# Rework of the start-up and tail schedule of the fp32-split bottleneck kernel: weight transposes, unit splits, last-unit operands and final stores

A Trainium2 kernel in raw Bass, reviewed for correctness before it was run.

## The reference

~~~python
import numpy as np
import jax
import jax.numpy as jnp
def _softmax(x, axis=-1):
    return jax.nn.softmax(x, axis=axis)
def _gelu(x):
    return jax.nn.gelu(x, approximate=True)
def _silu(x):
    return jax.nn.silu(x)
def _sigmoid(x):
    return jax.nn.sigmoid(x)
def _layernorm(x, axis=-1, eps=1e-5):
    m = jnp.mean(x, axis=axis, keepdims=True)
    v = jnp.var(x, axis=axis, keepdims=True)
    return (x - m) / jnp.sqrt(v + eps)
def _scatter_add(tgt, idx, src, axis=0):
    return tgt.at[idx].add(src)
def _segment_sum(src, seg, n):
    return jax.ops.segment_sum(src, seg, n)
kernel_name = 'mk_conv_seq_d1_conv_nchw1024_ef418f'
def setup_inputs(seed: int = 0):
    np.random.seed(seed)
    _w = jnp.asarray
    def _rec_inputs():
        import jax
        import jax.numpy as jnp
        _gk = jax.random.key(seed)
        x = -0.0002091 + 1 * jax.random.normal(jax.random.fold_in(_gk, 1), (128, 1024, 14, 14), jnp.float32)
        return x
    x = _rec_inputs()
    def _L0_conv_setup():
        import jax, jax.numpy as jnp
        import numpy as np
        from jax import lax
        T = 8
        def _dwconv_t(z, w, b):
            k = w.shape[2]
            p = (k - 1) // 2
            out = lax.conv_general_dilated(z, w, window_strides=(1, 1), padding=[(p, p), (0, 0)], feature_group_count=z.shape[1], dimension_numbers=('NCHW', 'OIHW', 'NCHW'))
            return out + b[None, :, None, None]
        key = jax.random.key(seed)
        ks = jax.random.split(key, 13)
        C, IC, H, W, B = (1024, 512, 14, 14, 16)
        s = lambda k, shp, scale: jax.random.normal(k, shp, dtype=jnp.float32) * scale
        return {'x': s(ks[0], (B * T, C, H, W), 1.0), 'w1': s(ks[1], (IC, C, 1, 1), 0.03), 'b1': s(ks[2], (IC,), 0.02), 'wb1': s(ks[3], (IC, 1, 1, 1), 0.3), 'bb1': s(ks[4], (IC,), 0.02), 'wb2': s(ks[5], (IC, 1, 3, 1), 0.3), 'bb2': s(ks[6], (IC,), 0.02), 'wb3': s(ks[7], (IC, 1, 5, 1), 0.3), 'bb3': s(ks[8], (IC,), 0.02), 'wb4': s(ks[9], (IC, 1, 7, 1), 0.3), 'bb4': s(ks[10], (IC,), 0.02), 'w2': s(ks[11], (C, IC, 1, 1), 0.03), 'b2': s(ks[12], (C,), 0.02)}
    _L0_conv_all = _L0_conv_setup()
    _L0_conv_in = {k: v for k, v in _L0_conv_all.items() if k in ('w1', 'b1', 'wb1', 'bb1', 'wb2', 'bb2', 'wb3', 'bb3', 'wb4', 'bb4', 'w2', 'b2', )}
    del _L0_conv_all
    return {
        "x": x,
        "L0_conv_w1": _L0_conv_in["w1"],
        "L0_conv_b1": _L0_conv_in["b1"],
        "L0_conv_wb1": _L0_conv_in["wb1"],
        "L0_conv_bb1": _L0_conv_in["bb1"],
        "L0_conv_wb2": _L0_conv_in["wb2"],
        "L0_conv_bb2": _L0_conv_in["bb2"],
        "L0_conv_wb3": _L0_conv_in["wb3"],
        "L0_conv_bb3": _L0_conv_in["bb3"],
        "L0_conv_wb4": _L0_conv_in["wb4"],
        "L0_conv_bb4": _L0_conv_in["bb4"],
        "L0_conv_w2": _L0_conv_in["w2"],
        "L0_conv_b2": _L0_conv_in["b2"],
    }
def reference(x, L0_conv_w1, L0_conv_b1, L0_conv_wb1, L0_conv_bb1, L0_conv_wb2, L0_conv_bb2, L0_conv_wb3, L0_conv_bb3, L0_conv_wb4, L0_conv_bb4, L0_conv_w2, L0_conv_b2):
    import jax
    import jax.numpy as jnp
    def _L0_conv_ref(x, w1, b1, wb1, bb1, wb2, bb2, wb3, bb3, wb4, bb4, w2, b2):
        import jax, jax.numpy as jnp
        import numpy as np
        from jax import lax
        T = 8
        def _dwconv_t(z, w, b):
            k = w.shape[2]
            p = (k - 1) // 2
            out = lax.conv_general_dilated(z, w, window_strides=(1, 1), padding=[(p, p), (0, 0)], feature_group_count=z.shape[1], dimension_numbers=('NCHW', 'OIHW', 'NCHW'))
            return out + b[None, :, None, None]
        BT, C, H, W = x.shape
        B = BT // T
        IC = w1.shape[0]
        y = jnp.einsum('nchw,oc->nohw', x, w1[:, :, 0, 0]) + b1[None, :, None, None]
        z = y.reshape(B, T, IC, H, W).transpose(0, 3, 4, 2, 1).reshape(B * H * W, IC, T, 1)
        out = _dwconv_t(z, wb1, bb1) + _dwconv_t(z, wb2, bb2) + _dwconv_t(z, wb3, bb3) + _dwconv_t(z, wb4, bb4)
        out = out.reshape(B, H, W, IC, T).transpose(0, 4, 3, 1, 2).reshape(BT, IC, H, W)
        out = jnp.einsum('nihw,oi->nohw', out, w2[:, :, 0, 0]) + b2[None, :, None, None]
        return x + out
    def _gn(v, G=32, eps=1e-5):
        B_, C_, H_, W_ = v.shape
        g = v.reshape(B_, G, C_ // G, H_, W_)
        m = jnp.mean(g, axis=(2, 3, 4), keepdims=True)
        s = jnp.var(g, axis=(2, 3, 4), keepdims=True)
        return ((g - m) / jnp.sqrt(s + eps)).reshape(v.shape)
    def _ln_c(v, eps=1e-6):
        m = jnp.mean(v, axis=1, keepdims=True)
        s = jnp.var(v, axis=1, keepdims=True)
        return (v - m) / jnp.sqrt(s + eps)
    def _ln_t(v, eps=1e-5):
        m = jnp.mean(v, axis=-1, keepdims=True)
        s = jnp.var(v, axis=-1, keepdims=True)
        return (v - m) / jnp.sqrt(s + eps)
    def _to_tokens(v):
        B_, C_, H_, W_ = v.shape
        return v.reshape(B_, C_, H_ * W_).transpose(0, 2, 1)
    def _from_tokens(t, like):
        B_, C_, H_, W_ = like.shape
        return t.transpose(0, 2, 1).reshape(B_, C_, H_, W_)
    x = _L0_conv_ref(x, L0_conv_w1, L0_conv_b1, L0_conv_wb1, L0_conv_bb1, L0_conv_wb2, L0_conv_bb2, L0_conv_wb3, L0_conv_bb3, L0_conv_wb4, L0_conv_bb4, L0_conv_w2, L0_conv_b2)
    return x
_drawn_inputs = setup_inputs
def setup_inputs(seed=0):
    import zlib
    import numpy as np
    out = dict(_drawn_inputs(seed))
    spreads = {}
    factors = {'L0_conv_b1': 4.876,
     'L0_conv_bb1': 5.318,
     'L0_conv_bb2': 4.973,
     'L0_conv_bb3': 5.279,
     'L0_conv_bb4': 5.004,
     'L0_conv_b2': 3.561}
    for name, (base, spread) in spreads.items():
        noise = np.random.default_rng([zlib.crc32(name.encode()), seed]).standard_normal(out[name].shape)
        drawn = base * np.exp(spread * noise) if base else spread * noise
        out[name] = jnp.asarray(drawn.astype(out[name].dtype))
    for name, factor in factors.items():
        out[name] = (out[name] * factor).astype(out[name].dtype)
    return out
~~~

## The kernel before

This version passed the check below.

~~~python
from contextlib import ExitStack
import concourse.bass as bass
from concourse import mybir
P = 128
def bottleneck_kernel(nc, x, w1, b1, wb1, bb1, wb2, bb2, wb3, bb3, wb4, bb4, w2, b2, out):
    f32, f32r = mybir.dt.float32, mybir.dt.float32r
    ALU, ACT = mybir.AluOpType, mybir.ActivationFunctionType
    ds = bass.ds
    T = 8
    FRAMES, C, H, W = x.shape
    HID = w1.shape[0]
    HW = H * W
    CLIPS = FRAMES // T
    KB = C // P
    MB = HID // P
    PARTS = 4
    QUARTER = HW // PARTS
    COLS = T * QUARTER
    UNITS = CLIPS * PARTS
    PAIRS = KB // 2
    TAPS = wb4.shape[2]
    MID = TAPS // 2
    SIDE_TAPS = [MID + d for n in range(1, MID + 1) for d in (-n, n)]
    NT = 1 + len(SIDE_TAPS)
    WG = 8
    x_v = x.rearrange("(b t) (p k) h w -> b p t k (h w)", t=T, k=KB)
    out_v = out.rearrange("(b t) (p k) h w -> b p t k (h w)", t=T, k=KB)
    w1_v = w1.rearrange("(p m) c a b -> p m (c a b)", m=MB)
    w2_v = w2.rearrange("(p k) i a b -> p k (i a b)", k=KB)
    ctx = ExitStack()
    with ctx:
        def sb(name, shape, dt=f32):
            return ctx.enter_context(nc.sbuf_tensor(name, shape, dt))
        def sem(name):
            return ctx.enter_context(nc.semaphore(name))
        clips = sb("clips", [P, 2, T, KB, HW])
        w1_hi = sb("w1_hi", [P, KB, MB, P], f32r)
        w1_lo = sb("w1_lo", [P, KB, MB, P], f32r)
        w2_hi = sb("w2_hi", [P, MB, KB, P], f32r)
        w2_lo = sb("w2_lo", [P, MB, KB, P], f32r)
        x_hi = sb("x_hi", [P, KB, COLS], f32r)
        x_lo = sb("x_lo", [P, KB, COLS], f32r)
        d_hi = sb("d_hi", [P, MB, COLS], f32r)
        d_lo = sb("d_lo", [P, MB, COLS], f32r)
        yd = sb("yd", [P, MB + 1, COLS])
        b1_t = sb("b1_t", [P, MB])
        b2_t = sb("b2_t", [P, KB])
        tap1 = sb("tap1", [P, MB, wb1.shape[2]])
        tap2 = sb("tap2", [P, MB, wb2.shape[2]])
        tap3 = sb("tap3", [P, MB, wb3.shape[2]])
        taps = sb("taps", [P, MB, TAPS])
        bbs = sb("bbs", [P, 4, MB])
        bias = sb("bias", [P, MB])
        stage = clips[:, 1, :, :, :].rearrange("p t k s -> p (t k s)")
        w1_raw = stage[:, 0:MB * C].rearrange("p (m c) -> p m c", m=MB)
        w2_raw = stage[:, MB * C:MB * C + KB * HID].rearrange("p (k i) -> p k i", k=KB)
        ident = stage[:, MB * C + KB * HID:MB * C + KB * HID + P]
        y_ps = [ctx.enter_context(nc.psum_tensor(f"y_ps{m}", [P, 512], f32)) for m in range(MB)]
        o_ps = [ctx.enter_context(nc.psum_tensor(f"o_ps{n}", [P, 512], f32)) for n in range(4)]
        OB = len(o_ps)
        w1_loaded = [sem(f"w1_loaded{m}") for m in range(MB)]
        w2_loaded = sem("w2_loaded")
        params_loaded = sem("params_loaded")
        x_loaded = [sem(f"x_loaded{j}") for j in range(PAIRS)]
        out_stored = [sem(f"out_stored{j}") for j in range(PAIRS)]
        pool_step = sem("pool_step")
        ident_ready = sem("ident_ready")
        params_ready = sem("params_ready")
        w_transposed = sem("w_transposed")
        w_hi_ready = sem("w_hi_ready")
        x_hi_ready = sem("x_hi_ready")
        x_lo_ready = sem("x_lo_ready")
        x_pair_used = sem("x_pair_used")
        y_done = sem("y_done")
        y_copied = sem("y_copied")
        tap_done = sem("tap_done")
        d_hi_ready = sem("d_hi_ready")
        d_lo_ready = sem("d_lo_ready")
        o_done = sem("o_done")
        o_read = sem("o_read")
        def group_of(g):
            if g < WG:
                k = g
                return [w1_raw[:, m, k::KB] for m in range(MB)], w1_hi[:, k, :, :], w1_lo[:, k, :, :]
            j, half = divmod(g - WG, 2)
            ks = range(half * 4, half * 4 + 4)
            return ([w2_raw[:, k, j::MB] for k in ks], w2_hi[:, j, half * 4:half * 4 + 4, :],
                    w2_lo[:, j, half * 4:half * 4 + 4, :])
        def unit_x(v, k0, k1):
            slot, part = (v // PARTS) % 2, v % PARTS
            if isinstance(v, int):
                a = clips[:, slot, :, k0:k1, part * QUARTER:(part + 1) * QUARTER]
            else:
                a = clips[:, ds(slot, 1), :, k0:k1, ds(part * QUARTER, QUARTER)]
                a = a.rearrange("p o t k s -> p (o t) k s")
            return a.rearrange("p t k s -> p k t s")
        block = ctx.enter_context(nc.Block())
        @block.sync
        def _(sp):
            for m in range(MB):
                sp.dma_start(w1_raw[:, m, :], w1_v[:, m, :]).then_inc(w1_loaded[m], 16)
            for j in range(PAIRS):
                sp.dma_start(clips[:, 0, :, 2 * j:2 * j + 2, :],
                             x_v[0, :, :, 2 * j:2 * j + 2, :]).then_inc(x_loaded[j], 16)
            sp.dma_start(w2_raw, w2_v).then_inc(w2_loaded, 16)
            sp.wait_ge(w_transposed, 2 * WG)
            for j in range(PAIRS):
                sp.dma_start(clips[:, 1, :, 2 * j:2 * j + 2, :],
                             x_v[1, :, :, 2 * j:2 * j + 2, :]).then_inc(x_loaded[j], 16)
            def store(b, j):
                sp.wait_ge(o_read, 2 * WG + KB * (PARTS - 1) + 2 * (j + 1) + KB * PARTS * b)
                if isinstance(b, int):
                    dst, src = out_v[b], clips[:, b % 2, :, 2 * j:2 * j + 2, :]
                    dst = dst[:, :, 2 * j:2 * j + 2, :]
                else:
                    dst = out_v[ds(b, 1), :, :, 2 * j:2 * j + 2, :].rearrange("o p t k s -> (o p) t k s")
                    src = clips[:, ds(b % 2, 1), :, 2 * j:2 * j + 2, :].rearrange("p o t k s -> p (o t) k s")
                sp.dma_start(dst, src).then_inc(out_stored[j], 16)
            with sp.Fori(0, CLIPS - 2) as b:
                for j in range(PAIRS):
                    store(b, j)
                for j in range(PAIRS):
                    sp.wait_ge(out_stored[j], 16 * b + 16)
                    sp.dma_start(
                        clips[:, ds(b % 2, 1), :, 2 * j:2 * j + 2, :].rearrange("p o t k s -> p (o t) k s"),
                        x_v[ds(b + 2, 1), :, :, 2 * j:2 * j + 2, :].rearrange("o p t k s -> (o p) t k s"),
                    ).then_inc(x_loaded[j], 16)
            for b in (CLIPS - 2, CLIPS - 1):
                for j in range(PAIRS):
                    store(b, j)
            for j in range(PAIRS):
                sp.wait_ge(out_stored[j], 16 * CLIPS)
        @block.gpsimd
        def _(pool):
            nc.gpsimd.memset(ident, 0.0).then_inc(pool_step, 1)
            pool.wait_ge(pool_step, 1)
            nc.gpsimd.affine_select(out=ident, in_=ident, compare_op=ALU.not_equal, fill=1.0, base=0,
                                    pattern=[[-1, P]], channel_multiplier=1).then_inc(ident_ready, 1)
            pool.wait_ge(params_loaded, 16 * 10)
            n = 1
            for t in (tap3, tap2, tap1):
                half = t.shape[2] // 2
                mid = taps[:, :, MID - half:MID + half + 1]
                nc.gpsimd.tensor_tensor(mid, mid, t[:, :, :], ALU.add).then_inc(pool_step, 1)
                n += 1
                pool.wait_ge(pool_step, n)
            nc.gpsimd.tensor_tensor(bias[:, :], bbs[:, 0, :], bbs[:, 1, :], ALU.add).then_inc(pool_step, 1)
            pool.wait_ge(pool_step, n + 1)
            nc.gpsimd.tensor_tensor(bias[:, :], bias[:, :], bbs[:, 2, :], ALU.add).then_inc(pool_step, 1)
            pool.wait_ge(pool_step, n + 2)
            nc.gpsimd.tensor_tensor(bias[:, :], bias[:, :], bbs[:, 3, :], ALU.add).then_inc(params_ready, 1)
        @block.tensor
        def _(pe):
            def transpose_group(g):
                if g == 0:
                    pe.wait_ge(ident_ready, 1)
                if g == WG:
                    pe.wait_ge(w2_loaded, 16)
                if g >= OB:
                    pe.wait_ge(o_read, g - OB + 1)
                blocks, _, _ = group_of(g)
                for n, w in enumerate(blocks):
                    if g == 0:
                        pe.wait_ge(w1_loaded[n], 16)
                    last = nc.tensor.transpose(o_ps[g % OB][:, n * P:(n + 1) * P], w, ident)
                last.then_inc(w_transposed, 1)
            def conv1(v, first=False):
                for k in range(KB):
                    if first:
                        pe.wait_ge(o_read, k + 1)
                    if k % 2 == 0:
                        pe.wait_ge(x_lo_ready, PAIRS * v + (k // 2 + 1))
                    for m in range(MB):
                        if k == 0 and not first:
                            pe.wait_ge(y_copied, MB * v + (m + 1 - MB))
                        hi, lo = w1_hi[:, k, m, :], w1_lo[:, k, m, :]
                        y = y_ps[m][:, 0:COLS]
                        nc.tensor.matmul(y, hi, x_hi[:, k, :], start=(k == 0), stop=False)
                        nc.tensor.matmul(y, hi, x_lo[:, k, :], start=False, stop=False)
                        last = nc.tensor.matmul(y, lo, x_hi[:, k, :], start=False, stop=(k == KB - 1))
                        if k == KB - 1:
                            last.then_inc(y_done, 1)
                        elif k % 2 == 1 and m == MB - 1:
                            last.then_inc(x_pair_used, 1)
            def conv2(v):
                pe.wait_ge(d_lo_ready, MB * v + MB)
                for k in range(KB):
                    pe.wait_ge(o_read, 2 * WG + k + 1 - OB + KB * v)
                    o = o_ps[k % OB][:, 0:COLS]
                    for j in range(MB):
                        hi, lo = w2_hi[:, j, k, :], w2_lo[:, j, k, :]
                        nc.tensor.matmul(o, hi, d_hi[:, j, :], start=(j == 0), stop=False)
                        nc.tensor.matmul(o, hi, d_lo[:, j, :], start=False, stop=False)
                        last = nc.tensor.matmul(o, lo, d_hi[:, j, :], start=False, stop=(j == MB - 1))
                    last.then_inc(o_done, 1)
            for g in range(WG):
                transpose_group(g)
            conv1(0, first=True)
            for g in range(WG, 2 * WG):
                transpose_group(g)
            pe.wait_ge(o_read, 2 * WG)
            with pe.Fori(0, UNITS - 1) as u:
                conv1(u + 1)
                conv2(u)
            conv2(UNITS - 1)
        @block.scalar
        def _(act):
            for dst, src in ((taps[:, :, :], wb4), (tap3[:, :, :], wb3), (tap2[:, :, :], wb2),
                             (tap1[:, :, :], wb1)):
                act.dma_start(dst, src.rearrange("(p m) a t b -> p m (a t b)", m=MB)).then_inc(params_loaded, 16)
            for dst, src in ((bbs[:, 0, :], bb1), (bbs[:, 1, :], bb2), (bbs[:, 2, :], bb3),
                             (bbs[:, 3, :], bb4), (b1_t[:, :], b1), (b2_t[:, :], b2)):
                act.dma_start(dst, src.rearrange("(p m) -> p m", p=P)).then_inc(params_loaded, 16)
            def weights_hi(g):
                act.wait_ge(w_transposed, g + 1)
                _, hi, _ = group_of(g)
                src = o_ps[g % OB][:, :].rearrange("p (n c) -> p n c", c=P)
                nc.scalar.activation(hi, src, ACT.Copy).then_inc(w_hi_ready, 1)
            def split_x(v, j, first=False):
                act.wait_ge(x_loaded[j], 16 * (v // PARTS) + 16)
                if not first:
                    if j < PAIRS - 1:
                        act.wait_ge(x_pair_used, (PAIRS - 1) * v + (j + 1 - (PAIRS - 1)))
                    else:
                        act.wait_ge(y_done, MB * v)
                dst = x_hi[:, 2 * j:2 * j + 2, :].rearrange("p k (t s) -> p k t s", t=T)
                nc.scalar.activation(dst, unit_x(v, 2 * j, 2 * j + 2), ACT.Copy).then_inc(x_hi_ready, 1)
            def copy_y(v, m, first=False):
                act.wait_ge(y_done, MB * v + (m + 1))
                if not first:
                    act.wait_ge(d_lo_ready, MB * v)
                nc.scalar.activation(yd[:, m, :], y_ps[m][:, 0:COLS], ACT.Identity,
                                     bias=b1_t[:, m:m + 1]).then_inc(y_copied, 1)
            def split_d(v, m, first=False):
                act.wait_ge(tap_done, NT * MB * v + NT * (m + 1))
                if not first and m == 0:
                    act.wait_ge(o_done, KB * v)
                nc.scalar.activation(d_hi[:, m, :], yd[:, (m - 1) % (MB + 1), :], ACT.Copy).then_inc(d_hi_ready, 1)
            for g in range(WG):
                weights_hi(g)
            for j in range(PAIRS):
                split_x(0, j, first=True)
            for g in range(WG, 2 * WG):
                weights_hi(g)
            for j in range(PAIRS):
                split_x(1, j)
            act.wait_ge(params_ready, 1)
            for m in range(MB):
                copy_y(0, m, first=True)
            def beside(u, first=False, x_too=True):
                for m in range(MB):
                    split_d(u, m, first)
                if x_too:
                    for j in range(PAIRS - 1):
                        split_x(u + 2, j)
                for m in range(MB):
                    copy_y(u + 1, m)
                if x_too:
                    split_x(u + 2, PAIRS - 1)
            beside(0, first=True)
            with act.Fori(1, UNITS - 2) as u:
                beside(u)
            beside(UNITS - 2, x_too=False)
            for m in range(MB):
                split_d(UNITS - 1, m)
        @block.vector
        def _(dve):
            def weights_lo(g):
                dve.wait_ge(w_hi_ready, g + 1)
                _, hi, lo = group_of(g)
                src = o_ps[g % OB][:, :].rearrange("p (n c) -> p n c", c=P)
                nc.vector.tensor_tensor(lo, src, hi.bitcast(f32), ALU.subtract).then_inc(o_read, 1)
            def split_x(v, j):
                dve.wait_ge(x_hi_ready, PAIRS * v + (j + 1))
                hi = x_hi[:, 2 * j:2 * j + 2, :].bitcast(f32).rearrange("p k (t s) -> p k t s", t=T)
                lo = x_lo[:, 2 * j:2 * j + 2, :].rearrange("p k (t s) -> p k t s", t=T)
                nc.vector.tensor_tensor(lo, unit_x(v, 2 * j, 2 * j + 2), hi, ALU.subtract).then_inc(x_lo_ready, 1)
            def depthwise(v, m):
                dve.wait_ge(y_copied, MB * v + (m + 1))
                if m > 0:
                    dve.wait_ge(tap_done, NT * MB * v + NT * m)
                d, y = yd[:, (m - 1) % (MB + 1), :], yd[:, m, :]
                nc.vector.tensor_scalar(d, y, taps[:, m, MID:MID + 1], bias[:, m:m + 1],
                                        ALU.mult, ALU.add).then_inc(tap_done, 1)
                for n, tap in enumerate(SIDE_TAPS):
                    shift = (tap - MID) * QUARTER
                    to = slice(max(0, -shift), COLS - max(0, shift))
                    of = slice(max(0, shift), COLS - max(0, -shift))
                    dve.wait_ge(tap_done, NT * MB * v + (NT * m + n + 1))
                    nc.vector.scalar_tensor_tensor(d[:, to], y[:, of], taps[:, m, tap:tap + 1], d[:, to],
                                                   ALU.mult, ALU.add).then_inc(tap_done, 1)
            def split_d(v, m):
                dve.wait_ge(d_hi_ready, MB * v + (m + 1))
                nc.vector.tensor_tensor(d_lo[:, m, :], yd[:, (m - 1) % (MB + 1), :],
                                        d_hi[:, m, :].bitcast(f32), ALU.subtract).then_inc(d_lo_ready, 1)
            def add_out(v, k):
                dve.wait_ge(o_done, KB * v + (k + 1))
                xs = unit_x(v, k, k + 1).rearrange("p k t s -> p (k t) s")
                o = o_ps[k % OB][:, 0:COLS].rearrange("p (t s) -> p t s", t=T)
                nc.vector.scalar_tensor_tensor(xs, o, b2_t[:, k:k + 1], xs, ALU.add, ALU.add).then_inc(o_read, 1)
            for g in range(WG):
                weights_lo(g)
            for j in range(PAIRS):
                split_x(0, j)
            for g in range(WG, 2 * WG):
                weights_lo(g)
            for j in range(PAIRS):
                split_x(1, j)
            dve.wait_ge(params_ready, 1)
            for m in range(MB):
                depthwise(0, m)
            def beside(u, x_too=True):
                for m in range(MB):
                    split_d(u, m)
                if x_too:
                    for j in range(PAIRS - 1):
                        split_x(u + 2, j)
                for m in range(MB):
                    depthwise(u + 1, m)
                    for k in range(2 * m, 2 * m + 2):
                        add_out(u, k)
                    if m == 0 and x_too:
                        split_x(u + 2, PAIRS - 1)
            with dve.Fori(0, UNITS - 2) as u:
                beside(u)
            beside(UNITS - 2, x_too=False)
            for m in range(MB):
                split_d(UNITS - 1, m)
            for k in range(KB):
                add_out(UNITS - 1, k)
_INS = ['x', 'L0_conv_w1', 'L0_conv_b1', 'L0_conv_wb1', 'L0_conv_bb1', 'L0_conv_wb2', 'L0_conv_bb2',
        'L0_conv_wb3', 'L0_conv_bb3', 'L0_conv_wb4', 'L0_conv_bb4', 'L0_conv_w2', 'L0_conv_b2']
def kernel(**inputs):
    import numpy as _np
    import concourse.bacc as _bacc
    from concourse import mybir as _mybir
    from concourse.bass_utils import run_bass_kernel_spmd as _run
    nc = _bacc.Bacc("TRN2", target_bir_lowering=False, num_devices=1)
    arrays, args = {}, []
    for name in _INS:
        a = _np.ascontiguousarray(inputs[name])
        arrays[f"in_{name}_dram"] = a
        args.append(nc.dram_tensor(f"in_{name}_dram", a.shape, _mybir.dt.from_np(a.dtype), kind="ExternalInput").ap())
    shape = inputs['x'].shape
    out = nc.dram_tensor("out_dram", shape, _mybir.dt.float32, kind="ExternalOutput").ap()
    bottleneck_kernel(nc, *args, out)
    r = _run(nc, [arrays], core_ids=[0])
    return r.results[0]["out_dram"]
~~~

## The change

The change shortens the serial start and end of the pipeline. The w2 transposes are spread between the k steps of unit 1's first convolution, and the Scalar and Vector prologues are interleaved to match. conv2 now waits for its operand one hidden block at a time. The last unit writes its split operand into the idle front halves of `x_hi` and `x_lo`, so it need not wait for the previous conv2, and the last clip's final pair is stored one k block at a time.

~~~diff
--- before.py
+++ after.py
@@ -77,8 +77,9 @@
         d_hi_ready = sem("d_hi_ready")
         d_lo_ready = sem("d_lo_ready")
         o_done = sem("o_done")
         o_read = sem("o_read")
+        last_hi, last_lo = x_hi[:, 0:MB, :], x_lo[:, 0:MB, :]
         def group_of(g):
             if g < WG:
                 k = g
                 return [w1_raw[:, m, k::KB] for m in range(MB)], w1_hi[:, k, :, :], w1_lo[:, k, :, :]
@@ -125,12 +126,16 @@
                         clips[:, ds(b % 2, 1), :, 2 * j:2 * j + 2, :].rearrange("p o t k s -> p (o t) k s"),
                         x_v[ds(b + 2, 1), :, :, 2 * j:2 * j + 2, :].rearrange("o p t k s -> (o p) t k s"),
                     ).then_inc(x_loaded[j], 16)
             for b in (CLIPS - 2, CLIPS - 1):
-                for j in range(PAIRS):
+                for j in range(PAIRS if b < CLIPS - 1 else PAIRS - 1):
                     store(b, j)
+            for k in (KB - 2, KB - 1):
+                sp.wait_ge(o_read, 2 * WG + KB * (UNITS - 1) + k + 1)
+                sp.dma_start(out_v[CLIPS - 1][:, :, k, :],
+                             clips[:, (CLIPS - 1) % 2, :, k, :]).then_inc(out_stored[PAIRS - 1], 16)
             for j in range(PAIRS):
-                sp.wait_ge(out_stored[j], 16 * CLIPS)
+                sp.wait_ge(out_stored[j], 16 * CLIPS + (16 if j == PAIRS - 1 else 0))
         @block.gpsimd
         def _(pool):
             nc.gpsimd.memset(ident, 0.0).then_inc(pool_step, 1)
             pool.wait_ge(pool_step, 1)
@@ -163,9 +168,9 @@
                     if g == 0:
                         pe.wait_ge(w1_loaded[n], 16)
                     last = nc.tensor.transpose(o_ps[g % OB][:, n * P:(n + 1) * P], w, ident)
                 last.then_inc(w_transposed, 1)
-            def conv1(v, first=False):
+            def conv1(v, first=False, then=lambda k: None):
                 for k in range(KB):
                     if first:
                         pe.wait_ge(o_read, k + 1)
                     if k % 2 == 0:
@@ -181,29 +186,32 @@
                         if k == KB - 1:
                             last.then_inc(y_done, 1)
                         elif k % 2 == 1 and m == MB - 1:
                             last.then_inc(x_pair_used, 1)
-            def conv2(v):
-                pe.wait_ge(d_lo_ready, MB * v + MB)
+                    then(k)
+            def conv2(v, d_hi=d_hi, d_lo=d_lo):
                 for k in range(KB):
                     pe.wait_ge(o_read, 2 * WG + k + 1 - OB + KB * v)
                     o = o_ps[k % OB][:, 0:COLS]
                     for j in range(MB):
+                        if k == 0:
+                            pe.wait_ge(d_lo_ready, MB * v + (j + 1))
                         hi, lo = w2_hi[:, j, k, :], w2_lo[:, j, k, :]
                         nc.tensor.matmul(o, hi, d_hi[:, j, :], start=(j == 0), stop=False)
                         nc.tensor.matmul(o, hi, d_lo[:, j, :], start=False, stop=False)
                         last = nc.tensor.matmul(o, lo, d_hi[:, j, :], start=False, stop=(j == MB - 1))
                     last.then_inc(o_done, 1)
             for g in range(WG):
                 transpose_group(g)
             conv1(0, first=True)
-            for g in range(WG, 2 * WG):
-                transpose_group(g)
+            transpose_group(WG)
+            conv1(1, then=lambda k: transpose_group(WG + 1 + k) if k < WG - 1 else None)
             pe.wait_ge(o_read, 2 * WG)
-            with pe.Fori(0, UNITS - 1) as u:
+            conv2(0)
+            with pe.Fori(1, UNITS - 1) as u:
                 conv1(u + 1)
                 conv2(u)
-            conv2(UNITS - 1)
+            conv2(UNITS - 1, last_hi, last_lo)
         @block.scalar
         def _(act):
             for dst, src in ((taps[:, :, :], wb4), (tap3[:, :, :], wb3), (tap2[:, :, :], wb2),
                              (tap1[:, :, :], wb1)):
@@ -228,42 +236,56 @@
             def copy_y(v, m, first=False):
                 act.wait_ge(y_done, MB * v + (m + 1))
                 if not first:
                     act.wait_ge(d_lo_ready, MB * v)
+                if first and m == 0:
+                    act.wait_ge(params_loaded, 16 * 10)
                 nc.scalar.activation(yd[:, m, :], y_ps[m][:, 0:COLS], ACT.Identity,
                                      bias=b1_t[:, m:m + 1]).then_inc(y_copied, 1)
-            def split_d(v, m, first=False):
+            def split_d(v, m, first=False, hi=d_hi):
                 act.wait_ge(tap_done, NT * MB * v + NT * (m + 1))
                 if not first and m == 0:
-                    act.wait_ge(o_done, KB * v)
-                nc.scalar.activation(d_hi[:, m, :], yd[:, (m - 1) % (MB + 1), :], ACT.Copy).then_inc(d_hi_ready, 1)
-            for g in range(WG):
+                    if hi is d_hi:
+                        act.wait_ge(o_done, KB * v)
+                    else:
+                        act.wait_ge(y_done, MB * v + MB)
+                nc.scalar.activation(hi[:, m, :], yd[:, (m - 1) % (MB + 1), :], ACT.Copy).then_inc(d_hi_ready, 1)
+            for g in range(WG - 2):
                 weights_hi(g)
-            for j in range(PAIRS):
+            split_x(0, 0, first=True)
+            for g in range(WG - 2, WG):
+                weights_hi(g)
+            for j in range(1, PAIRS):
                 split_x(0, j, first=True)
-            for g in range(WG, 2 * WG):
-                weights_hi(g)
-            for j in range(PAIRS):
+            for j in range(PAIRS - 1):
                 split_x(1, j)
-            act.wait_ge(params_ready, 1)
             for m in range(MB):
                 copy_y(0, m, first=True)
-            def beside(u, first=False, x_too=True):
+            split_x(1, PAIRS - 1)
+            for n in range(WG // 2):
+                weights_hi(WG + 2 * n)
+                weights_hi(WG + 2 * n + 1)
+                if n > 0:
+                    split_x(2, n - 1)
+            for m in range(MB):
+                split_d(0, m, first=True)
+            for m in range(MB):
+                copy_y(1, m)
+            split_x(2, PAIRS - 1)
+            with act.Fori(1, UNITS - 2) as u:
                 for m in range(MB):
-                    split_d(u, m, first)
-                if x_too:
-                    for j in range(PAIRS - 1):
-                        split_x(u + 2, j)
+                    split_d(u, m)
+                for j in range(PAIRS - 1):
+                    split_x(u + 2, j)
                 for m in range(MB):
                     copy_y(u + 1, m)
-                if x_too:
-                    split_x(u + 2, PAIRS - 1)
-            beside(0, first=True)
-            with act.Fori(1, UNITS - 2) as u:
-                beside(u)
-            beside(UNITS - 2, x_too=False)
-            for m in range(MB):
-                split_d(UNITS - 1, m)
+                split_x(u + 2, PAIRS - 1)
+            for m in range(MB):
+                split_d(UNITS - 2, m)
+            for m in range(MB):
+                copy_y(UNITS - 1, m)
+            for m in range(MB):
+                split_d(UNITS - 1, m, hi=last_hi)
         @block.vector
         def _(dve):
             def weights_lo(g):
                 dve.wait_ge(w_hi_ready, g + 1)
@@ -288,45 +310,56 @@
                     of = slice(max(0, shift), COLS - max(0, -shift))
                     dve.wait_ge(tap_done, NT * MB * v + (NT * m + n + 1))
                     nc.vector.scalar_tensor_tensor(d[:, to], y[:, of], taps[:, m, tap:tap + 1], d[:, to],
                                                    ALU.mult, ALU.add).then_inc(tap_done, 1)
-            def split_d(v, m):
+            def split_d(v, m, hi=d_hi, lo=d_lo):
                 dve.wait_ge(d_hi_ready, MB * v + (m + 1))
-                nc.vector.tensor_tensor(d_lo[:, m, :], yd[:, (m - 1) % (MB + 1), :],
-                                        d_hi[:, m, :].bitcast(f32), ALU.subtract).then_inc(d_lo_ready, 1)
+                nc.vector.tensor_tensor(lo[:, m, :], yd[:, (m - 1) % (MB + 1), :],
+                                        hi[:, m, :].bitcast(f32), ALU.subtract).then_inc(d_lo_ready, 1)
             def add_out(v, k):
                 dve.wait_ge(o_done, KB * v + (k + 1))
                 xs = unit_x(v, k, k + 1).rearrange("p k t s -> p (k t) s")
                 o = o_ps[k % OB][:, 0:COLS].rearrange("p (t s) -> p t s", t=T)
                 nc.vector.scalar_tensor_tensor(xs, o, b2_t[:, k:k + 1], xs, ALU.add, ALU.add).then_inc(o_read, 1)
-            for g in range(WG):
+            for g in range(WG - 2):
                 weights_lo(g)
-            for j in range(PAIRS):
+            split_x(0, 0)
+            for g in range(WG - 2, WG):
+                weights_lo(g)
+            for j in range(1, PAIRS):
                 split_x(0, j)
-            for g in range(WG, 2 * WG):
-                weights_lo(g)
-            for j in range(PAIRS):
+            for j in range(PAIRS - 1):
                 split_x(1, j)
             dve.wait_ge(params_ready, 1)
             for m in range(MB):
                 depthwise(0, m)
-            def beside(u, x_too=True):
-                for m in range(MB):
-                    split_d(u, m)
-                if x_too:
-                    for j in range(PAIRS - 1):
-                        split_x(u + 2, j)
+                if m == 0:
+                    split_x(1, PAIRS - 1)
+                weights_lo(WG + 2 * m)
+                weights_lo(WG + 2 * m + 1)
+                if m > 0:
+                    split_x(2, m - 1)
+            for m in range(MB):
+                split_d(0, m)
+            def beside_conv2(u, split_x2=True, last=False):
                 for m in range(MB):
                     depthwise(u + 1, m)
                     for k in range(2 * m, 2 * m + 2):
                         add_out(u, k)
-                    if m == 0 and x_too:
+                    if m == 0 and split_x2:
                         split_x(u + 2, PAIRS - 1)
-            with dve.Fori(0, UNITS - 2) as u:
-                beside(u)
-            beside(UNITS - 2, x_too=False)
-            for m in range(MB):
-                split_d(UNITS - 1, m)
+                    if last:
+                        split_d(u + 1, m, last_hi, last_lo)
+            beside_conv2(0)
+            with dve.Fori(1, UNITS - 2) as u:
+                for m in range(MB):
+                    split_d(u, m)
+                for j in range(PAIRS - 1):
+                    split_x(u + 2, j)
+                beside_conv2(u)
+            for m in range(MB):
+                split_d(UNITS - 2, m)
+            beside_conv2(UNITS - 2, split_x2=False, last=True)
             for k in range(KB):
                 add_out(UNITS - 1, k)
 _INS = ['x', 'L0_conv_w1', 'L0_conv_b1', 'L0_conv_wb1', 'L0_conv_bb1', 'L0_conv_wb2', 'L0_conv_bb2',
         'L0_conv_wb3', 'L0_conv_bb3', 'L0_conv_wb4', 'L0_conv_bb4', 'L0_conv_w2', 'L0_conv_b2']
~~~

## The check

The check is the build for the chip, then a run in the instruction-level simulator with its race detector on. The run must end, and the outputs must be finite and agree with the reference within bounds. The ways it can end:

A. it passes
B. a data race: two accesses to the same memory (SBUF, PSUM or DRAM) that nothing orders, a PSUM bank conflict among them
C. a semaphore race: a wait that different increments can meet, or an increment or clear that is not ordered with a wait and can change what the wait sees
D. deadlock or hang: instructions wait on each other for ever, whether the build finds the cycle, the simulator stops, or the run times out
E. NaN or inf turns up in an output or on the way
F. wrong values: finite, but they differ from the reference by more than the check allows
G. a read of memory that was never written or still holds another tile's data, or an access out of bounds
H. the build refuses the kernel: no space, an operand or instruction that the hardware rules do not allow, or a check of the builder such as low-precision accumulation
I. the chip stops the program with an error

## The review, before the run

Constants: KB=8, MB=4, PAIRS=4, OB=4, WG=8, UNITS=64, NT=7, CLIPS=16.

**Prologue, deadlock.** PE now runs T0..T7, conv1(0), T8, then conv1(1) with T9..T15 after k=0..6.
- T12..T15 wait for `o_read` >= 9..12, which are weights_lo(8..11).
- Vector runs depthwise(0,0), split_x(1,3), lo(8), lo(9), depthwise(0,1), lo(10), lo(11), split_x(2,0), and so on.
- lo(8) needs only T8. lo(9), lo(10) and lo(11) need T9..T11, whose waits 6..8 are met by the w1 groups.
- conv1(1) at k=6 needs `x_lo_ready` >= 8, which is split_x(1,3). Vector runs it after depthwise(0,0). Scalar runs it after copy_y(0,3), needing only `y_done` >= 4.
- Scalar's split_x(2,0..2) wait for `x_pair_used` >= 4, 5, 6, given by k=1, 3, 5 of conv1(1). Each comes before the transposes that Scalar has already consumed.

No cycle was found.

**Ordering of counted semaphores.** `x_hi_ready` and `x_lo_ready` are still raised in (unit, pair) order: (0,0..3), (1,0..2), (1,3), (2,0..2), (2,3). `o_read` receives its 16 weight increments before add_out(0,0), so `2 * WG + ...` keeps its meaning.

**PSUM.** Transposes use only `o_ps`, while the open conv1(1) groups sit in `y_ps`; these are separate banks, so no start flag clears another group's bits. Each bank is reused only after `o_read >= g - OB + 1`. conv2(0) follows `pe.wait_ge(o_read, 2 * WG)`, so all of w2 hi/lo is ready and banks 0..3 are read out. conv1(1) overwrites `y_ps[m]` only after `y_copied` >= m+1.

**Staging area.** Clip 1 overwrites w1_raw, w2_raw and ident after `w_transposed` >= 16. T15 is now inside conv1(1), but the count still covers every transpose. By then all clip 0 loads have been consumed, so `x_loaded[j]` never has two loads in flight.

**`b1_t`.** Scalar no longer waits for `params_ready`. It waits for `params_loaded` >= 160, the full total of ten DMAs, which covers `b1_t`. Vector still waits for `params_ready` before `taps` and `bias`.

**conv2's per-block wait.** At k=0, block j waits for `d_lo_ready >= MB*v + j + 1`, so all four are covered before k=1. `d_hi` is rewritten only after `o_done >= KB * v`, and `d_lo` only after the following `d_hi_ready`.

**Last unit's borrowed buffers (least trusted).** split_d(63) writes x_hi[0:4] after `y_done` >= 256, so conv1(63) has finished reading `x_hi` and `x_lo`. Vector's earlier read of `x_hi` in split_x(63) is ordered through `x_lo_ready`, PE, then `y_done`. Vector writes `last_lo` after `d_hi_ready` >= 252+m+1, so it inherits that order. No split_x(64) exists. conv2(62) reads `d_hi`/`d_lo`, now untouched.

The interleaving depthwise(63,m), add_out(62,2m..2m+1), split_d(63,m) needs conv2(62) and Scalar's split_d(63,m), neither of which waits for conv2(63). Slots agree: depthwise(63,m+1) writes `yd[m]`, while split_d(63,m) reads `yd[(m-1)%5]`. The dtypes (f32r) and row length 392 match, and `hi is d_hi` selects the right wait.

**`yd`.** copy_y(1,m) waits for `d_lo_ready` >= 4, so all unit 0 readers are done. The later trips are unchanged.

**Loop ranges.** PE runs u=1..62: conv1(2..63), conv2(1..62), with conv2(0) and conv2(63) outside. Scalar and Vector run u=1..61, with units 0 and 62 peeled; split_x reaches 63 and depthwise reaches 63. Each unit occurs once.

**Final stores.** Pair 3 gets 15 whole-pair stores plus two k stores: 17×16 = 272, which equals the wait `16 * CLIPS + 16`. The k=6 and k=7 stores wait for `o_read` >= 527 and 528; the total is 16+512 = 528. The k=6 store's bytes are disjoint from add_out(63,7). Only the full total is waited for, as with the earlier overlapping stores. Source and destination are both [128, 8, 196].

**Numerics.** The arithmetic and accumulation order inside each bank are unchanged. There are no new uninitialised reads and no new allocation.

Chances: A 90%, B 4%, C 1%, D 2%, E 0.5%, F 1%, G 0.5%, H 1%, I 0%.
Forecast: A.

## The result

The version passed the check.

## Which parts matter

Each of these was run through the same check:

- the change without its part at lines 199 to 265 (from `for g in range(WG, 2 * WG):`) of the kernel before: deadlocked ("DeadlockException: Deadlock detected! / simulate(): machine quiescent with 44 timeline(s) still parked — deadlock: /   core 0 I-1044: parked on SemWait { wait: SyncWait { sync_type: semaphore, id: 119, ant_name: Some("x_hi_ready"), wait_mode: sem_ge_imm, wait_value: Some(5), wait_reg: None }, receive_overhead_ns: 7 }")

## Why

The version passed, and the one run with a part left out bears directly on the prologue.

**Prologue order across PE, Scalar and Vector.** The left-out part covers PE's main sequence and all of Scalar's reordering. Vector kept the new order. The run stopped with a wait on `x_hi_ready` for value 5. Only Vector's `dve.wait_ge(x_hi_ready, PAIRS * v + (j + 1))` waits on that semaphore, and 5 is `split_x(1, 0)`.

In code order for that run:
- Vector has `split_x(1, j)` for j = 0..2, then `depthwise(0, m)`, then `weights_lo(WG + 2 * m)`.
- The old Scalar has `weights_hi(g)` for g = 8..15, then `split_x(1, j)`.
- The old PE has transposes 8..15 straight after `conv1(0, first=True)`.

Eight w1 groups bring `o_read` to 8, so transposes 8..11 run and Scalar evacuates them. Transpose 12 waits for `o_read` >= 9, which is Vector's `weights_lo(8)`. That lies behind Vector's parked `split_x(1, 0)`. Scalar waits for transpose 12 in `weights_hi(12)`, ahead of the `split_x(1, 0)` that would raise `x_hi_ready` to 5. The tool printed Vector's wait; the other two places follow by counting.

The full change breaks this cycle because Scalar also puts `for j in range(PAIRS - 1): split_x(1, j)` ahead of `weights_hi(WG + 2 * n)`. PE matches with `then=lambda k: transpose_group(WG + 1 + k)`. Restoring only PE's old order, or only Scalar's, also closes a cycle by counting (not run):
- Old PE alone waits for `o_read` 16 before conv1(1). Scalar stops at `split_x(2, 0)`, which needs `x_pair_used` >= 4 from conv1(1).
- Old Scalar alone waits for transpose 9. That transpose follows k = 0 of conv1(1), which needs Scalar's `split_x(1, 0)`.

**Borrowed buffers of the last unit.** `last_hi` and `last_lo` are the first four blocks of `x_hi` and `x_lo`. Scalar writes after `act.wait_ge(y_done, MB * v + MB)`, that is 256, so conv1(63) has read both buffers. Vector writes `last_lo` after `d_hi_ready`, which follows that write.

The separate buffer also keeps the tail live. Had Scalar kept `act.wait_ge(o_done, KB * v)`, it would wait for 504, the end of conv2(62). That conv2 at k = 6 needs `o_read` 515, which is `add_out(62, 2)`. Vector places that after `split_d(63, 0)`, which waits for Scalar: a deadlock by counting (not run).

**PSUM.** The interleaved transposes write `o_ps`, while the open sums of conv1(1) sit in `y_ps`. These are separate full-bank tensors, so no transpose touches a partial sum. A transpose into a `y_ps` bank could have spoiled one, by writing its columns or by clearing its written bits; the Trainium skill's PSUM page says that one group clearing another's bits raises no error. Before conv2(0), `pe.wait_ge(o_read, 2 * WG)` covers both the w2 halves and the four banks.

**Parameters.** `act.wait_ge(params_loaded, 16 * 10)` replaces `params_ready` on Scalar and is the full total of ten DMAs. A smaller value could have passed before `b1_t` landed.

**Per-block wait in conv2.** `pe.wait_ge(d_lo_ready, MB * v + (j + 1))` stands in the k = 0 pass, so all four blocks are covered for later k.

**Final stores.** `out_stored[PAIRS - 1]` receives 15 whole-pair stores and two single-k stores, 17 × 16 = 272, equal to the wait. The last k store waits for `o_read` 16 + 504 + 8 = 528, the total.

**Not settled.** The left-out run stopped in the prologue, so it says nothing about the tail, the `params_loaded` wait or the per-block wait. Those rest on counting and on the pass of the whole.

## On a chip

The pass does not show that the new schedule is faster on a chip, since no timing is shown. The two last stores share `out_stored[PAIRS - 1]` while both may be in flight. The Trainium skill's DMA page says that intermediate counts do not tell which data landed, and it advises one semaphore per transfer in flight. Here the wait that follows the two stores is for the full 272, which is reached when all of them have landed.

## The review in hindsight

The forecast was right. The step that bears on the left-out run was the prologue trace: "lo(8) needs only T8", together with "T12..T15 wait for `o_read` >= 9..12", ties the late bank releases to earlier transposes. The left-out run failed on a cycle through such a release.

There is one real gap. The Vector order in the review begins at depthwise(0,0) and skips `split_x(1, 0..2)`, which both engines now run before any w2 evacuation. That is where the left-out run parked, at `x_hi_ready` >= 5. The review checked the semaphore's increment order there, but did not say that Scalar's matching move keeps the wait live.

It called the borrowed buffers the least trusted place and closed them with correct lines. It noted that neither conv2(62) nor Scalar's split_d(63,m) waits for conv2(63). It did not say that the old `o_done` wait would have deadlocked with the new Vector order.

## What to carry to other kernels

When a prologue is reordered on several engines, list each engine's instructions in order and, for every wait, find the producer's position in its own list. Moving one engine without its partners can turn a safe order into a cycle, as the left-out run showed. Count a bank-recycling wait such as `o_read` across the whole sequence, because a cycle may not show until the spare banks are used up, as at transpose 12 in the left-out run.
